# Graph attention layer with normalisation and a top-2 mixture-of-experts feed-forward

A Trainium2 kernel in raw Bass, and a series of changes to it. Each change is traced through the code, then its result is given.

The kernel builds five in-order instruction queues, `V`, `S`, `T`, `G` and `D`, and every cross-engine order is a named mark: a semaphore and the value it must reach. Phase A normalises 49 node tiles, multiplies them by `w_cat`, writes node rows to DRAM and keeps the destination terms in `tile_base`. Phase B takes the edges in 104 groups of 8 chunks, gathers source rows, forms the logits through one-hot matmuls, keeps a running maximum and adds weighted sums into `acc`. Phase C finishes the attention output and routes each node to two experts, and phase D runs 113 slot tiles through the expert layers. The regions of SBUF and the eight PSUM banks are reused from phase to phase, so a buffer is free only when its marks say so.

## The inputs

The reference program's inputs, by name, type and shape:

~~~text
x: float32 [6250, 256]
src: int32 [100000]
dst: int32 [100000]
L0_gnn_W: float32 [8, 256, 32]
L0_gnn_a_src: float32 [8, 32, 1]
L0_gnn_a_dst: float32 [8, 32, 1]
L0_ffn_gate_w: float32 [256, 16]
L0_ffn_gate_b: float32 [16]
L0_ffn_w1: float32 [16, 256, 512]
L0_ffn_b1: float32 [16, 512]
L0_ffn_w2: float32 [16, 512, 256]
L0_ffn_b2: float32 [16, 256]
L0_ffn_gamma: float32 [256]
L0_ffn_beta: float32 [256]
~~~

## The kernel

This version passes the check below. Parts that the changes do not touch are left out, as marked.

~~~python
from contextlib import ExitStack
import concourse.bass as bass
from concourse import mybir
from concourse.alu_op_type import AluOpType as ALU
ACT = mybir.ActivationFunctionType
AXIS_FREE = mybir.AxisListType.X
F32 = mybir.dt.float32
I32 = mybir.dt.int32
U32 = mybir.dt.uint32
P = 128
NODES = 6250
EDGES = 100000
HEADS, F_IN, F_OUT = 8, 256, 32
EXPERTS, HIDDEN, TOP_K = 16, 512, 2
LN_EPS = 1e-5
SUM_EPS = 1e-10
SLOPE = 0.2
FAR_BELOW = -1e30
EXP_TOP = 80.0
TILES = -(-NODES // P)
LAST_ROWS = NODES - (TILES - 1) * P
CHUNKS = -(-EDGES // P)
GROUP = 8
GROUPS = -(-(CHUNKS + TILES - 1) // GROUP)
STEPS = GROUPS * GROUP
STEP_BLOCKS = -(-STEPS // P)
ROW = F_IN + HEADS
AD = HEADS + 1
BATCH = 7
BATCHES = TILES // BATCH
SLOT_TILES = (NODES * TOP_K + EXPERTS * (P - 1)) // P
BLOCKS = EXPERTS * TILES
NO_ROW = 1 << 20
KC = F_IN // P
FC = HIDDEN // P
assert TILES % BATCH == 0 and SLOT_TILES <= P and ROW <= 512
class Marks:
    def __init__(self):
        self.at = {}
    def put(self, name, sem, value):
        assert name not in self.at, name
        self.at[name] = (sem, value)
class Queue:
    def __init__(self, marks, sem):
        self.marks, self.sem, self.count, self.items = marks, sem, 0, []
    def do(self, emit, name=None):
        if name is not None:
            self.count += 1
            self.marks.put(name, self.sem, self.count)
        self.items.append(("do", emit, self.sem if name is not None else None))
    def dma(self, emit, counter, name):
        counter[1] += 16
        if name is not None:
            self.marks.put(name, counter[0], counter[1])
        self.items.append(("dma", emit, counter[0]))
    def wait(self, *names):
        for name in names:
            self.items.append(("wait", name, None))
    def emit(self, eng):
        passed = {}
        for kind, what, sem in self.items:
            if kind == "wait":
                s, value = self.marks.at[what]
                if passed.get(s.name, 0) < value:
                    eng.wait_ge(s, value)
                    passed[s.name] = value
            else:
                ins = what(eng)
                if sem is not None:
                    ins.then_inc(sem, 16 if kind == "dma" else 1)
def build_program(nc, x, src, dst, w_gnn, a_src, a_dst, gate_w, gate_b, w1, b1, w2, b2, gamma, beta, out):
    ctx = ExitStack()
    with ctx:
        ctx.enter_context(nc.allow_non_contiguous_dma(reason="one dst per chunk, few and small"))
        def sb(name, shape, dt=F32):
            return ctx.enter_context(nc.sbuf_tensor(name, shape, dt))
        def dram(name, shape, dt=F32):
            return nc.dram_tensor(name, shape, dt, kind="Internal").ap()
        def sem(name):
            return ctx.enter_context(nc.semaphore(name))
        def counter(name):
            return [sem(name), 0]
# ... lines 83 to 92 left out
        region2 = sb("region2", [P, 7 * 1024 + 512])
        region3 = sb("region3", [P, 2 * STEPS + 24 * P])
        x_all = region0[:, 0:TILES * F_IN].rearrange("p (t f) -> p t f", f=F_IN)
        w1_sb = region0[:, :]
        w2_sb = region1[:, :]
        acc = region1[:, 0:TILES * ROW]
        acc_t = acc.rearrange("p (t c) -> p t c", c=ROW)
        over_chunks = region1[:, 0:10 * CHUNKS].rearrange("p (n c) -> p n c", c=CHUNKS)
        first_bc, delta_bc, iota_chunk, junk = [over_chunks[:, n, :] for n in range(4)]
        row_a, row_b, row_c, row_d = [over_chunks[0:1, n, :] for n in range(4, 8)]
        ends_i = over_chunks[0:1, 8:10, :].bitcast(I32)
        blank = region1[0:BLOCKS // BATCH, 10 * CHUNKS:10 * CHUNKS + BATCH * P].bitcast(I32)
        behind = TILES * ROW
        def next_behind(parts, width):
            nonlocal behind
            behind += width
            return region1[0:parts, behind - width:behind]
        rows_i = next_behind(P, 4 * P).rearrange("p (s m) -> p s m", m=P).bitcast(I32)
        rows_f = next_behind(P, 4 * P).rearrange("p (s m) -> p s m", m=P)
        w_cat = next_behind(P, KC * (ROW + HEADS)).rearrange("p (c m) -> p c m", c=KC)
        a_bc = next_behind(P, 2 * F_IN).rearrange("p (n f) -> p n f", n=2)
        b1_rows = next_behind(EXPERTS, HIDDEN)
        pad_i = next_behind(1, 2 * P).bitcast(I32)
        assert behind <= EXPERTS * FC * F_IN
        dloc = region3[:, 0:STEPS]
        src_idx = region3[:, STEPS:2 * STEPS].bitcast(U32)
        oh_base = 2 * STEPS
        onehot = region3[:, oh_base:oh_base + 16 * P].rearrange("p (s m) -> p s m", m=P)
        onehot_t = region3[:, oh_base + 16 * P:oh_base + 24 * P].rearrange("p (s m) -> p s m", m=P)
        b2_bc = region3[:, 0:EXPERTS * F_IN]
        cut = [0, TILES * EXPERTS, TILES * 8, TILES * 8, (TILES + 1) * EXPERTS]
        logits, top_v, top_i, base = [
            region3[:, sum(cut[:n + 1]):sum(cut[:n + 2])].rearrange("p (t e) -> p t e", e=e)
            for n, e in enumerate((EXPERTS, 8, 8, EXPERTS))]
        top_i = top_i.bitcast(U32)
        iota_row_i = sb("iota_row_i", [P, P], I32)
        iota_row = sb("iota_row", [P, P])
        iota_col_i = sb("iota_col_i", [P, 1], I32)
# ... lines 131 to 133 left out
        ones = sb("ones", [P, P])
        kcol_i = sb("kcol_i", [P, STEP_BLOCKS], I32)
        kcol = sb("kcol", [P, STEP_BLOCKS])
        step_c = sb("step_c", [P, STEP_BLOCKS])
        step_ci = sb("step_ci", [P, STEP_BLOCKS], U32)
        step_d = sb("step_d", [P, STEP_BLOCKS])
        step_t = sb("step_t", [P, STEP_BLOCKS])
        step_t128 = sb("step_t128", [P, STEP_BLOCKS])
        step_tc = sb("step_tc", [P, STEP_BLOCKS])
        tile_row = sb("tile_row", [1, STEP_BLOCKS * P], I32)
        tfirst = sb("tfirst", [1, GROUPS])
        tile_base = sb("tile_base", [P, TILES, AD])
        stats = sb("stats", [P, BATCH, 6])
        mean_var = sb("mean_var", [P, TILES, 2])
# ... lines 148 to 192 left out
        bank = [ctx.enter_context(nc.psum_tensor(f"bank{i}", [P, 512], F32)) for i in range(8)]
        marks = Marks()
        V = Queue(marks, sem("vector_done"))
        S = Queue(marks, sem("scalar_done"))
        T = Queue(marks, sem("tensor_done"))
        G = Queue(marks, sem("pool_done"))
        D = Queue(marks, sem("sync_done"))
        def copy_s(out_, in_):
            return lambda e: e.activation(out_, in_, ACT.Copy)
        ld = {n: counter(f"ld_{n}") for n in ("dstcopy", "srccopy", "ends", "wg", "gate", "b1")}
        D.dma(lambda e: e.dma_start(dst_pad[0:EDGES].rearrange("(a b) -> a b", a=16),
                                    dst.rearrange("(a b) -> a b", a=16)), ld["dstcopy"], None)
        D.dma(lambda e: e.dma_start(src_pad[0:EDGES].rearrange("(a b) -> a b", a=16),
                                    src.rearrange("(a b) -> a b", a=16)), ld["srccopy"], None)
        D.dma(lambda e: e.dma_start(ends_i[:, 0, :], dst.rearrange("(a n) -> a n", a=1)[:, 0:EDGES:P]),
              ld["ends"], None)
        D.dma(lambda e: e.dma_start(ends_i[:, 1, 0:CHUNKS - 1],
                                    dst.rearrange("(a n) -> a n", a=1)[:, P - 1:EDGES:P]), ld["ends"], None)
        D.dma(lambda e: e.dma_start(ends_i[:, 1, CHUNKS - 1:CHUNKS],
                                    dst.rearrange("(a n) -> a n", a=1)[:, EDGES - 1:EDGES]), ld["ends"], "ends")
        for c in range(KC):
            D.dma(lambda e, c=c: e.dma_start(w_cat[:, c, 0:F_IN].rearrange("p (h o) -> p h o", o=F_OUT),
                                             w_gnn[:, c * P:(c + 1) * P, :].rearrange("h p o -> p h o")),
                  ld["wg"], None)
        for n, a in enumerate((a_src, a_dst)):
            D.dma(lambda e, n=n, a=a: e.dma_start(
                a_bc[:, n, :], a.rearrange("h o x -> (x h o)").partition_broadcast(P)), ld["wg"], "wg" if n == 1 else None)
        xl = [counter(f"ld_x{q}") for q in range(BATCHES)]
        V.do(lambda e: e.memset(x_all[:, TILES - 1, :], 0.0), "x_tail")
        for q in range(BATCHES):
            full = BATCH if q < BATCHES - 1 else BATCH - 1
            r0 = q * BATCH * P
            D.dma(lambda e, q=q, full=full, r0=r0: e.dma_start(
                x_all[:, q * BATCH:q * BATCH + full, :],
                x[r0:r0 + full * P, :].rearrange("(t p) f -> p t f", p=P)), xl[q],
                ("x", q) if full == BATCH else None)
        D.wait("x_tail")
        D.dma(lambda e: e.dma_start(x_all[0:LAST_ROWS, TILES - 1, :], x[(TILES - 1) * P:NODES, :]),
# ... lines 231 to 234 left out
        G.do(lambda e: e.iota(iota_col_i[:, :], [[0, 1]], base=0, channel_multiplier=1))
        G.do(lambda e: e.iota(kcol_i[:, :], [[P, STEP_BLOCKS]], base=0, channel_multiplier=1))
        G.do(lambda e: e.iota(junk.bitcast(I32), [[1, CHUNKS]], base=0, channel_multiplier=0), "iotas")
        G.do(lambda e: e.memset(blank[:, :], NO_ROW), "blank")
# ... lines 239 to 242 left out
        S.dma(lambda e: e.dma_start(src_pad[EDGES:].rearrange("(a n) -> a n", a=1), pad_i[:, 0:tail]),
              ld["srccopy"], "src_pad")
        S.dma(lambda e: e.dma_start(dst_pad[EDGES:].rearrange("(a n) -> a n", a=1), pad_i[:, P:P + tail]),
              ld["dstcopy"], "dst_pad")
# ... lines 247 to 294 left out
        for n, to in enumerate((first_bc, delta_bc)):
            for b in range(2):
                lo, hi = b * 512, min(CHUNKS, b * 512 + 512)
                S.wait(("chunk_bc", n, b))
                S.do(copy_s(to[:, lo:hi], bank[2 * n + b][:, 0:hi - lo]), ("chunk_sb", n, b))
        V.wait(("chunk_sb", 1, 1))
# ... lines 301 to 307 left out
        for b in range(STEP_BLOCKS):
            V.do(lambda e, b=b: e.scalar_tensor_tensor(junk, iota_chunk, step_c[:, b:b + 1], delta_bc,
                                                       ALU.is_equal, ALU.mult,
                                                       accum_out=step_d[:, b:b + 1]), ("delta", b))
            V.wait(("delta", b))
        V.do(lambda e: e.tensor_tensor(step_t[:, :], step_d[:, :], kcol[:, :], ALU.add), "step_t")
        V.wait("step_t")
# ... lines 315 to 317 left out
        for n, col in enumerate((step_tc, step_t)):
            for b in range(STEP_BLOCKS):
                T.do(lambda e, n=n, b=b, col=col: e.transpose(
                    bank[2 * n + b // 4][0:1, (b % 4) * P:(b % 4 + 1) * P], col[:, b:b + 1], ident[:, :]),
                    ("tile_tr", n, b))
        V.wait(("tile_tr", 0, STEP_BLOCKS - 1))
        V.do(lambda e: e.tensor_copy(tile_row[:, 0:512], bank[0][0:1, :]))
        V.do(lambda e: e.tensor_copy(tile_row[:, 512:STEP_BLOCKS * P], bank[1][0:1, 0:STEP_BLOCKS * P - 512]),
             "tile_row")
        V.wait(("tile_tr", 1, STEP_BLOCKS - 1))
        half = 512 // GROUP
        V.do(lambda e: e.tensor_copy(tfirst[:, 0:half], bank[2][0:1, 0:512:GROUP]))
        V.do(lambda e: e.tensor_copy(tfirst[:, half:GROUPS], bank[3][0:1, 0:(GROUPS - half) * GROUP:GROUP]),
             "tfirst")
        rows_d = [counter(f"rows_dma{i}") for i in range(4)]
        for b in range(STEP_BLOCKS):
            if b == 0:
                G.wait("step_ci", "src_pad", "dst_pad")
            for n, table in enumerate((src_pad, dst_pad)):
                slot = 2 * (b % 2) + n
                if b >= 2:
                    G.wait(("rows_f", b - 2, n))
                G.dma(lambda e, b=b, slot=slot, table=table: e.indirect_dma_start(
                    rows_i[:, slot, :], None, table.rearrange("(c e) -> c e", e=P),
                    bass.IndirectOffsetOnAxis(step_ci[:, b:b + 1], 0)), rows_d[slot], ("rows", b, n))
        G.wait(("delta", STEP_BLOCKS - 1), "tfirst", ("chunk_bc", 1, 1), "table0")
        G.do(lambda e: e.memset(acc, 0.0), "acc0")
        for b in range(STEP_BLOCKS):
            for n in range(2):
                slot = 2 * (b % 2) + n
                V.wait(("rows", b, n))
                if b >= 2:
                    V.wait(("rows_tr", b - 2, n))
                if n == 0:
                    V.do(lambda e, slot=slot: e.tensor_copy(rows_f[:, slot, :], rows_i[:, slot, :]),
                         ("rows_f", b, n))
                else:
                    V.do(lambda e, slot=slot, b=b: e.tensor_scalar(
                        rows_f[:, slot, :], rows_i[:, slot, :], step_t128[:, b:b + 1], None, ALU.subtract),
# ... lines 357 to 360 left out
                elif b == 0:
                    T.wait("tfirst")
                T.do(lambda e, slot=slot: e.transpose(bank[slot][:, 0:P], rows_f[:, slot, :], ident[:, :]),
                     ("rows_tr", b, n))
                w = min(P, STEPS - b * P)
                to = (src_idx, dloc)[n][:, b * P:b * P + w]
                S.wait(("rows_tr", b, n))
                S.do(copy_s(to, bank[slot][:, 0:w]), ("rows_sb", b, n))
        tmp_a = region2[:, 7 * 1024:7 * 1024 + F_IN]
        for c in range(KC):
            for n in range(2):
                V.wait("wg")
                V.do(lambda e, c=c, n=n: e.tensor_tensor(tmp_a, w_cat[:, c, 0:F_IN], a_bc[:, n, :], ALU.mult),
                     ("wa", c, n))
                V.wait(("wa", c, n))
                V.do(lambda e, c=c, n=n: e.tensor_reduce(
                    w_cat[:, c, F_IN + HEADS * n:F_IN + HEADS * (n + 1)],
                    tmp_a.rearrange("p (h o) -> p h o", o=F_OUT), AXIS_FREE, ALU.add), ("w_cat", c, n))
                V.wait(("w_cat", c, n))
        xn_buf = region2[:, 0:1024].rearrange("p (s f) -> p s f", f=F_IN)
        xt_buf = region2[:, 1024:2048].rearrange("p (s f) -> p s f", f=F_IN)
        s_buf = region2[:, 2048:3072].rearrange("p (s f) -> p s f", f=F_IN)
        h_buf = region2[:, 3072:3072 + 8 * ROW].rearrange("p (s c) -> p s c", c=ROW)
        h_out = [counter(f"h_out{i}") for i in range(2)]
        s_out = [counter(f"s_out{i}") for i in range(4)]
        def rstd_of(tag, t0, n):
            V.wait((tag, "aggr", t0 + n - 1))
            V.do(lambda e: e.tensor_scalar(var_eps[:, t0:t0 + n], mean_var[:, t0:t0 + n, 1], LN_EPS, None,
                                           ALU.add), (tag, "var_eps", t0))
            S.wait((tag, "var_eps", t0))
            S.do(lambda e: e.activation(std[:, t0:t0 + n], var_eps[:, t0:t0 + n], ACT.Sqrt), (tag, "std", t0))
            V.wait((tag, "std", t0))
            V.do(lambda e: e.reciprocal(rstd[:, t0:t0 + n], std[:, t0:t0 + n]), (tag, "rstd", t0))
        def stats_of(tag, t, tile_ap):
            k = t % BATCH
            V.do(lambda e: e.bn_stats(stats[:, k, :], tile_ap), (tag, "stats", t))
            V.wait((tag, "stats", t))
            V.do(lambda e: e.bn_aggr(mean_var[:, t, :], stats[:, k, :]), (tag, "aggr", t))
        H_GROUP = 4
        def a_stats(q):
            V.wait(("x", q))
            for t in range(q * BATCH, (q + 1) * BATCH):
                stats_of("A", t, x_all[:, t, :])
            rstd_of("A", q * BATCH, BATCH)
        a_stats(0)
        T.wait(("w_cat", KC - 1, 1))
        for t in range(TILES):
# ... lines 408 to 425 left out
            if t == 0:
                T.wait(("rows_sb", STEP_BLOCKS - 1, 1))
            if t >= 2:
                T.wait(("A_xt", t - 2))
            for c in range(KC):
                T.do(lambda e, t=t, c=c, s4=s4: e.transpose(
                    bank[t % 2][:, c * P:(c + 1) * P], xn_buf[:, s4, c * P:(c + 1) * P], ident[:, :]),
                    ("A_tr", t) if c == KC - 1 else None)
            S.wait(("A_tr", t))
            if t >= 4:
                S.wait(("A_mm", t - 4))
            S.do(copy_s(xt_buf[:, s4, :], bank[t % 2][:, 0:F_IN]), ("A_xt", t))
            def a_matmul(t):
                s4 = t % 4
                T.wait(("A_xt", t))
                if t >= 2:
                    T.wait(("A_h", t - 2), ("A_ad", t - 2))
                for c in range(KC):
                    T.do(lambda e, t=t, c=c, s4=s4: e.matmul(
                        bank[2 + t % 2][:, 0:ROW + HEADS], xt_buf[:, s4, c * P:(c + 1) * P], w_cat[:, c, :],
                        start=(c == 0), stop=(c == KC - 1)), ("A_mm", t) if c == KC - 1 else None)
                s8 = t % 8
                S.wait(("A_mm", t))
                if t >= 8 and t % H_GROUP == 0:
                    S.wait(("h_out", t // H_GROUP - 2))
                S.do(copy_s(h_buf[:, s8, :], bank[2 + t % 2][:, 0:ROW]), ("A_h", t))
                S.do(copy_s(tile_base[:, t, 0:HEADS], bank[2 + t % 2][:, ROW:ROW + HEADS]), ("A_ad", t))
                if t % H_GROUP == H_GROUP - 1 or t == TILES - 1:
                    g = t // H_GROUP
                    n = t % H_GROUP + 1
                    D.wait(("A_h", t))
                    D.dma(lambda e, g=g, n=n: e.dma_start(
                        node_rows[g * H_GROUP * P:(g * H_GROUP + n) * P, :].rearrange("(t p) c -> p t c", p=P),
                        h_buf[:, (g % 2) * H_GROUP:(g % 2) * H_GROUP + n, :]), h_out[g % 2], ("h_out", g))
            if t >= 1:
                a_matmul(t - 1)
        a_matmul(TILES - 1)
        H_OUTS = (TILES - 1) // H_GROUP + 1
        T.wait("b1", ("A_h", TILES - 1), ("A_ad", TILES - 1))
        for f in range(FC):
            T.do(lambda e, f=f: e.transpose(bank[7][:, f * EXPERTS:(f + 1) * EXPERTS],
                                            b1_rows[:, f * P:(f + 1) * P], ident[0:EXPERTS, 0:EXPERTS]),
                 ("b1_tr", f))
        S.wait(("b1_tr", FC - 1))
        S.do(copy_s(b1_col[:, :, :].rearrange("p c e -> p (c e)"), bank[7][:, 0:FC * EXPERTS]), "b1_col")
        w1_ld = counter("ld_w1")
        D.wait(("A_xn", TILES - 1), ("A_s", TILES - 1))
        for e0 in range(0, EXPERTS, 4):
            for c in range(KC):
                D.dma(lambda e, e0=e0, c=c: e.dma_start(
                    w1_sb.rearrange("p (x c f) -> p x c f", c=KC, f=HIDDEN)[:, e0:e0 + 4, c, :],
                    w1[e0:e0 + 4, c * P:(c + 1) * P, :].rearrange("x p f -> p x f")), w1_ld,
                    "w1" if e0 + 4 == EXPERTS and c == KC - 1 else None)
        gathered = region2[:, 0:3 * GROUP * ROW].rearrange("p (s j c) -> p s j c", s=3, c=ROW)
        row_in = [counter(f"row_in{i}") for i in range(3)]
        for g in range(GROUPS):
            if g == 0:
                for i in (H_OUTS - 2, H_OUTS - 1):
                    G.wait(("h_out", i))
                G.wait(("rows_sb", STEP_BLOCKS - 1, 0))
                for t in range(TILES - 4, TILES):
                    G.wait(("s_out", t))
                G.wait(("A_mm", TILES - 1))
            if g >= 3:
                G.wait(("agg", g - 3, GROUP - 1))
            for j in range(GROUP):
                k = g * GROUP + j
                G.dma(lambda e, g=g, j=j, k=k: e.indirect_dma_start(
                    gathered[:, g % 3, j, :], None, node_rows,
                    bass.IndirectOffsetOnAxis(src_idx[:, k:k + 1], 0)), row_in[g % 3],
                    ("row_in", g) if j == GROUP - 1 else None)
        TR_BANKS, Z_BANKS, M_BANK, AGG_BANKS = (0, 1), (2, 3), 4, (5, 6, 7)
        def b_onehot(g):
            if g == 0:
                V.wait(("rows_sb", STEP_BLOCKS - 1, 1))
            if g >= 2:
                V.wait(("agg", g - 2, GROUP - 1))
            for j in range(GROUP):
                k = g * GROUP + j
                V.do(lambda e, g=g, j=j, k=k: e.tensor_scalar(
                    onehot[:, (g % 2) * GROUP + j, :], iota_row[:, :], dloc[:, k:k + 1], None, ALU.is_equal),
                    ("onehot", g, j) if j % 4 == 3 else None)
        def b_transposes(g):
            for half in range(2):
                T.wait(("onehot", g, half * 4 + 3))
                if g >= 1:
                    T.wait(("oh_t", g - 1, half))
                for j in range(half * 4, half * 4 + 4):
                    T.do(lambda e, g=g, j=j, half=half: e.transpose(
                        bank[TR_BANKS[half]][:, (j % 4) * P:(j % 4 + 1) * P],
                        onehot[:, (g % 2) * GROUP + j, :], ident[:, :]),
                        ("oh_tr", g, half) if j % 4 == 3 else None)
                S.wait(("oh_tr", g, half))
                if g >= 1:
                    S.wait(("ad_mm", g - 1))
                S.do(copy_s(onehot_t[:, half * 4:half * 4 + 4, :].rearrange("p s m -> p (s m)"),
                            bank[TR_BANKS[half]][:, :]), ("oh_t", g, half))
        def b_attn_dst(g):
            T.wait(("oh_t", g, 1))
            if g == 0:
                T.wait("tile_row", "inits", ("A_ad", TILES - 1))
            if g >= 2:
                T.wait(("z_add", g - 2), ("cap", g - 2))
            def emit(e, g=g):
                _, tiles = nc.values_load_multi_w_load_instructions(
                    tile_row[0:1, g * GROUP:(g + 1) * GROUP], engines=[mybir.EngineType.PE], min_val=0,
                    max_val=TILES - 1, skip_runtime_bounds_check_because="the value was clamped on chip")
                flat = tile_base[:, :, :].rearrange("p t c -> p (t c)")
                for j in range(GROUP):
                    ins = e.matmul(bank[Z_BANKS[g % 2]][:, j * AD:(j + 1) * AD], onehot_t[:, j, :],
                                   flat[:, bass.ds(tiles[j] * AD, AD)], start=True, stop=True)
                return ins
            T.do(emit, ("ad_mm", g))
            S.wait(("ad_mm", g))
            if g >= 2:
                S.wait(("z_cap", g - 2))
            S.do(lambda e, g=g: e.activation(
                cap[:, g % 2, :],
                bank[Z_BANKS[g % 2]][:, 0:GROUP * AD].rearrange("p (j c) -> p j c", c=AD)[:, :, HEADS],
                ACT.Copy, bias=FAR_BELOW, scale=-2.0 * FAR_BELOW), ("cap", g))
        def b_logits(g):
            zg = z[:, g % 2, :, :]
            V.wait(("row_in", g), ("cap", g))
            if g >= 2:
                V.wait(("p", g - 2))
            V.do(lambda e: e.tensor_tensor(
                zg, bank[Z_BANKS[g % 2]][:, 0:GROUP * AD].rearrange("p (j c) -> p j c", c=AD)[:, :, 0:HEADS],
                gathered[:, g % 3, :, F_IN:ROW], ALU.add), ("z_add", g))
            V.wait(("z_add", g))
            V.do(lambda e: e.scalar_tensor_tensor(zg, zg, SLOPE, zg, ALU.mult, ALU.max), ("z_relu", g))
            V.wait(("z_relu", g), ("cap", g))
            V.do(lambda e: e.tensor_tensor(zg, zg, cap[:, g % 2, :].unsqueeze(2).broadcast_to(
                [P, GROUP, HEADS]), ALU.min), ("z_cap", g))
            V.wait(("z_cap", g))
            if g >= 2:
                V.wait(("max_tr", g - 2))
            V.do(lambda e: e.tensor_reduce(zmax[:, g % 2:g % 2 + 1], zg.rearrange("p j h -> p (j h)"),
                                           AXIS_FREE, ALU.max), ("zmax", g))
        def b_max_tr(g):
            T.wait(("zmax", g))
            if g >= 1:
                T.wait(("gmax", g - 1))
            T.do(lambda e: e.transpose(bank[M_BANK][0:1, 0:P], zmax[:, g % 2:g % 2 + 1], ident[:, :]),
                 ("max_tr", g))
        def b_max(g):
            V.wait(("max_tr", g))
            V.do(lambda e: e.tensor_reduce(gmax[:, g % 2:g % 2 + 1], bank[M_BANK][0:1, 0:P], AXIS_FREE,
                                           ALU.max), ("gmax", g))
            V.wait(("gmax", g))
            V.do(lambda e: e.tensor_tensor(run_max[:, g + 1:g + 2], run_max[:, g:g + 1],
                                           gmax[:, g % 2:g % 2 + 1], ALU.max), ("run_max", g))
        def b_max_bc(g):
            T.wait(("run_max", g))
            if g >= 1:
                T.wait(("neg_max", g - 1))
            T.do(lambda e: e.matmul(bank[M_BANK][:, P + 8:P + 9], ones[0:1, :], run_max[:, g + 1:g + 2],
                                    start=True, stop=True), ("max_bc", g))
        def b_exp(g):
            S.wait(("max_bc", g))
            S.do(lambda e: e.activation(neg_max[:, g + 1:g + 2], bank[M_BANK][:, P + 8:P + 9], ACT.Copy,
                                        scale=-1.0), ("neg_max", g))
            S.wait(("neg_max", g), ("z_cap", g))
            S.do(lambda e: e.activation(gathered[:, g % 3, :, F_IN:ROW], z[:, g % 2, :, :], ACT.Exp,
                                        bias=neg_max[:, g + 1:g + 2]), ("p", g))
            S.do(lambda e: e.activation(fall[:, g:g + 1], neg_max[:, g:g + 1], ACT.Exp, scale=-1.0,
                                        bias=neg_max[:, g + 1:g + 2]), ("fall", g))
        def b_weigh(g):
            V.wait(("p", g))
            for half in range(2):
                js = slice(half * 4, half * 4 + 4)
                hv = gathered[:, g % 3, js, 0:F_IN].rearrange("p j (h o) -> p j h o", o=F_OUT)
                pv = gathered[:, g % 3, js, F_IN:ROW].unsqueeze(3).broadcast_to([P, 4, HEADS, F_OUT])
                V.do(lambda e, hv=hv, pv=pv: e.tensor_tensor(hv, hv, pv, ALU.mult), ("weigh", g, half))
        def b_aggregate(g):
            for j in range(GROUP):
                k = g * GROUP + j
                T.wait(("weigh", g, j // 4))
                if k >= 3:
                    T.wait(("add", (k - 3) // GROUP, (k - 3) % GROUP))
                T.do(lambda e, g=g, j=j, k=k: e.matmul(
                    bank[AGG_BANKS[k % 3]][:, 0:ROW], onehot[:, (g % 2) * GROUP + j, :],
                    gathered[:, g % 3, j, :], start=True, stop=True), ("agg", g, j))
        def b_add(g):
            V.wait(("fall", g))
            if g == 0:
                V.wait("acc0", "tile_row", "t_done")
            regs = {}
            def load(e, g=g):
                _, regs[g] = nc.values_load_multi_w_load_instructions(
                    tile_row[0:1, g * GROUP:(g + 1) * GROUP], engines=[mybir.EngineType.DVE], min_val=0,
                    max_val=TILES - 1, skip_runtime_bounds_check_because="the value was clamped on chip")
            V.do(load)
            for j in range(GROUP):
                k = g * GROUP + j
                V.wait(("agg", g, j))
                if k >= 1:
                    V.wait(("add", (k - 1) // GROUP, (k - 1) % GROUP))
                def emit(e, g=g, j=j, k=k):
                    rows = acc[:, bass.ds(regs[g][j] * ROW, ROW)]
                    new = bank[AGG_BANKS[k % 3]][:, 0:ROW]
                    if j == 0:
                        return e.scalar_tensor_tensor(rows, rows, fall[:, g:g + 1], new, ALU.mult, ALU.add)
                    return e.tensor_tensor(rows, rows, new, ALU.add)
                V.do(emit, ("add", g, j))
        V.wait(("delta", STEP_BLOCKS - 1))
        V.do(lambda e: e.memset(zmax[:, :], FAR_BELOW), "t_done")
        b_onehot(0)
        b_transposes(0)
        b_attn_dst(0)
# ... lines 635 to 649 left out
        LAST = ("add", GROUPS - 1, GROUP - 1)
        T.wait("tfirst", LAST)
        T.do(lambda e: e.matmul(bank[0][:, 0:GROUPS], ones[0:1, :], tfirst[:, :], start=True, stop=True),
             "tfirst_bc")
# ... lines 654 to 691 left out
        def rows_of(table, q):
            return table[q * BATCH * P:(q + 1) * BATCH * P, :].rearrange("(t p) f -> p t f", p=P)
        def c_load(q):
            if q == 0:
                D.wait(("agg", GROUPS - 1, GROUP - 1))
            if q >= 2:
                D.wait(("x1_out", q - 2))
            D.dma(lambda e: e.dma_start(s_all[:, q % 2, :, :], rows_of(x_plus_xn, q)), s_in[q % 2], ("s_in", q))
        def c_residual(q):
            for t in range(q * BATCH, (q + 1) * BATCH):
                hv = acc_t[:, t, 0:F_IN].rearrange("p (h o) -> p h o", o=F_OUT)
                if t == 0:
                    V.wait("rsum")
                V.do(lambda e, t=t, hv=hv: e.tensor_tensor(
                    hv, hv, rsum[:, t, :].unsqueeze(2).broadcast_to([P, HEADS, F_OUT]), ALU.mult), ("C_gat", t))
                G.wait(("C_gat", t), ("s_in", q))
                G.do(lambda e, t=t, q=q: e.tensor_tensor(acc_t[:, t, 0:F_IN], acc_t[:, t, 0:F_IN],
                                                         s_all[:, q % 2, t % BATCH, :], ALU.add), ("C_x1", t))
# ... lines 710 to 816 left out
        def c_scatter(q):
            G.wait(("C_pos", q), "table0", "dest")
            for t in range(q * BATCH, (q + 1) * BATCH):
                rows = P if t < TILES - 1 else LAST_ROWS
                for k in range(TOP_K):
                    G.dma(lambda e, t=t, k=k, rows=rows: e.indirect_dma_start(
                        slot_table, bass.IndirectOffsetOnAxis(pos_i[0:rows, k, t:t + 1], 0),
                        dest_i[0:rows, t, k:k + 1], None), table_dma,
                        ("table", t) if k == TOP_K - 1 else None)
# ... lines 826 to 902 left out
        XG = 4
        at = 0
        def take(n, w):
            nonlocal at
            v = region2[:, at:at + n * w].rearrange("p (s f) -> p s f", f=w)
            at += n * w
            return v
# ... lines 910 to 915 left out
        def d_gather(j):
            if j == 0:
                G.wait("token")
                for q in (BATCHES - 2, BATCHES - 1):
                    G.wait(("y_out", q), ("x1_out", q))
            if j >= XG:
                G.wait(("D_xtr", j - XG))
            G.dma(lambda e: e.indirect_dma_start(xg_buf[:, j % XG, :], None, y0_rows,
                                                 bass.IndirectOffsetOnAxis(token_u[:, j:j + 1], 0)),
                  xg_in[j % XG], ("xg", j))
        def d_scatter(j):
            G.wait(("D_y", j))
            G.dma(lambda e: e.indirect_dma_start(
                choice_rows, bass.IndirectOffsetOnAxis(dest_u[:, j:j + 1], 0), y_buf[:, j % 3, :], None,
                bounds_check=NODES * TOP_K - 1, oob_is_err=False), yb_out[j % 3], ("yb_out", j))
        X_BANKS, HID_BANKS, HIDT_BANKS, Y_BANKS = (0, 1), (2, 3), (4, 5), (6, 7)
        def d_xtr(j):
            T.wait(("xg", j))
            if j == 0:
                T.wait("dest_u", "expert_row")
            if j >= 2:
                T.wait(("D_xt", j - 2))
            for c in range(KC):
                T.do(lambda e, c=c: e.transpose(bank[X_BANKS[j % 2]][:, c * P:(c + 1) * P],
                                                xg_buf[:, j % XG, c * P:(c + 1) * P], ident[:, :]),
                     ("D_xtr", j) if c == KC - 1 else None)
            S.wait(("D_xtr", j))
            if j >= 2:
                S.wait(("D_l1", j - 2))
            S.do(copy_s(xgt_buf[:, j % 2, :], bank[X_BANKS[j % 2]][:, 0:F_IN]), ("D_xt", j))
        def expert_of(e, j, kind):
            _, (v,) = nc.values_load_multi_w_load_instructions(
                expert_row[0:1, j:j + 1], engines=[kind], min_val=0, max_val=EXPERTS - 1,
                skip_runtime_bounds_check_because="the value was clamped on chip")
            return v
        def d_layer1(j):
            T.wait(("D_xt", j))
            if j == 0:
                T.wait("w1")
            if j >= 2:
                T.wait(("D_hid", j - 2))
            def emit(e):
                x_ = expert_of(e, j, mybir.EngineType.PE)
                for c in range(KC):
                    ins = e.matmul(bank[HID_BANKS[j % 2]][:, :], xgt_buf[:, j % 2, c * P:(c + 1) * P],
                                   flat_w1[:, bass.ds(x_ * (KC * HIDDEN) + c * HIDDEN, HIDDEN)],
                                   start=(c == 0), stop=(c == KC - 1))
                return ins
            T.do(emit, ("D_l1", j))
            V.wait(("D_l1", j))
            if j >= 2:
                V.wait(("D_htr", j - 2))
            V.do(lambda e: e.tensor_copy(hid_buf[:, j % 2, :], bank[HID_BANKS[j % 2]][:, :]), ("D_hid", j))
        def d_hidden(j):
            T.wait(("D_hid", j))
            if j >= 2:
                T.wait(("D_ht", j - 2))
            for f in range(FC):
                T.do(lambda e, f=f: e.transpose(bank[HIDT_BANKS[j % 2]][:, f * P:(f + 1) * P],
                                                hid_buf[:, j % 2, f * P:(f + 1) * P], ident[:, :]),
                     ("D_htr", j) if f == FC - 1 else None)
            S.wait(("D_htr", j))
            if j == 0:
                S.wait("expert_row", "b1_col")
            if j >= 2:
                S.wait(("D_l2", j - 2))
            def emit(e):
                x_ = expert_of(e, j, mybir.EngineType.Activation)
                flat_b1 = b1_col[:, :, :].rearrange("p c e -> p (c e)")
                for f in range(FC):
                    ins = e.activation(hidt_buf[:, j % 2, f * P:(f + 1) * P],
                                       bank[HIDT_BANKS[j % 2]][:, f * P:(f + 1) * P], ACT.Relu,
                                       bias=flat_b1[:, bass.ds(x_ + f * EXPERTS, 1)])
                return ins
            S.do(emit, ("D_ht", j))
        def d_layer2(j):
            T.wait(("D_ht", j))
            if j == 0:
                T.wait("w2")
            if j >= 2:
                T.wait(("D_y", j - 2))
            def emit(e):
                x_ = expert_of(e, j, mybir.EngineType.PE)
                for f in range(FC):
                    ins = e.matmul(bank[Y_BANKS[j % 2]][:, 0:F_IN], hidt_buf[:, j % 2, f * P:(f + 1) * P],
                                   flat_w2[:, bass.ds(x_ * (FC * F_IN) + f * F_IN, F_IN)],
                                   start=(f == 0), stop=(f == FC - 1))
                return ins
            T.do(emit, ("D_l2", j))
            V.wait(("D_l2", j))
            if j == 0:
                V.wait("b2", "expert_row")
            if j >= 3:
                V.wait(("yb_out", j - 3))
            def emit_y(e):
                x_ = expert_of(e, j, mybir.EngineType.DVE)
                return e.tensor_tensor(y_buf[:, j % 3, :], bank[Y_BANKS[j % 2]][:, 0:F_IN],
                                       b2_bc[:, bass.ds(x_ * F_IN, F_IN)], ALU.add)
            V.do(emit_y, ("D_y", j))
        for j in range(XG - 1):
            d_gather(j)
        d_xtr(0)
        for i in range(SLOT_TILES + 2):
            if i < SLOT_TILES:
                d_layer1(i)
            if 1 <= i <= SLOT_TILES:
                d_hidden(i - 1)
            if i + 1 < SLOT_TILES:
                d_xtr(i + 1)
            if i >= 2:
                d_layer2(i - 2)
            if i + XG - 1 < SLOT_TILES:
                d_gather(i + XG - 1)
            if i >= 2:
                d_scatter(i - 2)
        n_e = BATCH * F_IN
        e_slot = [region0[:, s * 4 * n_e:(s + 1) * 4 * n_e] for s in range(2)]
        e_y0 = [v[:, 0:n_e].rearrange("p (t f) -> p t f", f=F_IN) for v in e_slot]
# ... lines 1034 to 1038 left out
        for q in range(BATCHES):
            s = q % 2
            full = BATCH if q < BATCHES - 1 else BATCH - 1
            t0 = q * BATCH
            if q == 0:
                D.wait(("D_l1", SLOT_TILES - 1))
            if q >= 2:
                D.wait(("out", q - 2), ("E_g", t0 - BATCH - 1))
            D.dma(lambda e, q=q, s=s: e.dma_start(e_y0[s], rows_of(y0_rows, q)), e_in[s], None)
            D.dma(lambda e, q=q, s=s: e.dma_start(e_x1[s], rows_of(x1_beta, q)), e_in[s], ("e_in", q))
            if q == 0:
                for j in range(SLOT_TILES - 3, SLOT_TILES):
                    D.wait(("yb_out", j))
            D.dma(lambda e, q=q, s=s, full=full, t0=t0: e.dma_start(
# ... lines 1053 to 1102 left out
        def _(eng):
            D.emit(eng)
        @block.scalar
        def _(eng):
            S.emit(eng)
        @block.gpsimd
        def _(eng):
            G.emit(eng)
        @block.tensor
        def _(eng):
            T.emit(eng)
        @block.vector
        def _(eng):
            V.emit(eng)
_INS = ["x", "src", "dst", "L0_gnn_W", "L0_gnn_a_src", "L0_gnn_a_dst", "L0_ffn_gate_w", "L0_ffn_gate_b",
        "L0_ffn_w1", "L0_ffn_b1", "L0_ffn_w2", "L0_ffn_b2", "L0_ffn_gamma", "L0_ffn_beta"]
def kernel(**inputs):
# ... lines 1120 to 1125 left out
    for name in _INS:
        a = _np.ascontiguousarray(inputs[name])
        arrays[f"in_{name}"] = a
        args.append(nc.dram_tensor(f"in_{name}", a.shape, _mybir.dt.from_np(a.dtype), kind="ExternalInput").ap())
    args.append(nc.dram_tensor("out", (NODES, F_IN), _mybir.dt.float32, kind="ExternalOutput").ap())
# ... lines 1131 to 1134 left out
~~~

## The check

Each version is built for the chip and then run in the instruction-level simulator with its race detector on. The run must end, and the outputs must be finite and agree with the reference within bounds. A version can fail by a data race (a PSUM bank conflict among them), a semaphore race, a deadlock, NaN or inf, wrong values, a read of memory that it has not written, or a refusal by the build. The simulator fills memory that was never written with NaN and refuses most reads of bytes that still belong to an earlier tile.

## Change 1, to the kernel above

~~~diff
--- before.py
+++ after.py
@@ -1015,13 +1015,14 @@
         for j in range(XG - 1):
             d_gather(j)
         d_xtr(0)
+        d_xtr(1)
         for i in range(SLOT_TILES + 2):
             if i < SLOT_TILES:
                 d_layer1(i)
             if 1 <= i <= SLOT_TILES:
                 d_hidden(i - 1)
-            if i + 1 < SLOT_TILES:
-                d_xtr(i + 1)
+            if i + 2 < SLOT_TILES:
+                d_xtr(i + 2)
             if i >= 2:
                 d_layer2(i - 2)
             if i + XG - 1 < SLOT_TILES:
~~~

The change issues `d_xtr(1)` before the expert loop and has iteration `i` call `d_xtr(i + 2)` in place of `d_xtr(i + 1)`. Two things are to be checked: whether each slot of `xgt_buf` and each bank of `X_BANKS` is free before the earlier `d_xtr` refills it, and whether the in-order queues can still satisfy every `xg`, `D_xt` and `D_l1` wait.

`xgt_buf` and `X_BANKS` are both indexed by `j % 2`. In iteration `i`, `d_xtr(i + 2)` refills the bank of tile `i`. Its `T.wait(("D_xt", j - 2))` is `("D_xt", i)`, the copy that emptied that bank. Its own copy refills slot `i % 2` behind `("D_l1", i)`, the matmuls that read tile `i` there, queued at the top of the same iteration. `d_xtr(1)` follows `d_xtr(0)` in `T`, hence its waits for `"dest_u"` and `"expert_row"`, and waits for `("xg", 1)`, whose gather stands behind `G.wait("token")`.

The mark `("xg", i + 2)` comes from a gather queued before the loop for tile 2, and in iteration `i - 1` after that. From `i = 2` on, that gather waits for `("D_xtr", i - 2)`, queued in iteration `i - 4` or before the loop. `("D_xt", i)`, needed by `d_layer1(i)`, was queued in iteration `i - 2` or before the loop. Each of these waits names work queued earlier, so no circle forms. Tiles 0, 1 and 2 to 112 are each transposed once, all 113.

Verdict: it passes the check.

Result: the version passed the check.

## Change 2, to the kernel above

~~~diff
--- before.py
+++ after.py
@@ -216,7 +216,7 @@
                   ld["wg"], None)
         for n, a in enumerate((a_src, a_dst)):
             D.dma(lambda e, n=n, a=a: e.dma_start(
-                a_bc[:, n, :], a.rearrange("h o x -> (x h o)").partition_broadcast(P)), ld["wg"], "wg" if n == 1 else None)
+                a_bc[:, n, :], a.rearrange("h o x -> (x h o)").partition_broadcast(P)), ld["wg"], f"wg{n}")
         xl = [counter(f"ld_x{q}") for q in range(BATCHES)]
         V.do(lambda e: e.memset(x_all[:, TILES - 1, :], 0.0), "x_tail")
         for q in range(BATCHES):
@@ -369,7 +369,7 @@
         tmp_a = region2[:, 7 * 1024:7 * 1024 + F_IN]
         for c in range(KC):
             for n in range(2):
-                V.wait("wg")
+                V.wait(f"wg{n}")
                 V.do(lambda e, c=c, n=n: e.tensor_tensor(tmp_a, w_cat[:, c, 0:F_IN], a_bc[:, n, :], ALU.mult),
                      ("wa", c, n))
                 V.wait(("wa", c, n))
@@ -449,7 +449,9 @@
                 if t >= 8 and t % H_GROUP == 0:
                     S.wait(("h_out", t // H_GROUP - 2))
                 S.do(copy_s(h_buf[:, s8, :], bank[2 + t % 2][:, 0:ROW]), ("A_h", t))
-                S.do(copy_s(tile_base[:, t, 0:HEADS], bank[2 + t % 2][:, ROW:ROW + HEADS]), ("A_ad", t))
+                V.wait(("A_mm", t))
+                V.do(lambda e, t=t: e.tensor_copy(tile_base[:, t, 0:HEADS],
+                                                  bank[2 + t % 2][:, ROW:ROW + HEADS]), ("A_ad", t))
                 if t % H_GROUP == H_GROUP - 1 or t == TILES - 1:
                     g = t // H_GROUP
                     n = t % H_GROUP + 1
@@ -494,7 +496,7 @@
                     gathered[:, g % 3, j, :], None, node_rows,
                     bass.IndirectOffsetOnAxis(src_idx[:, k:k + 1], 0)), row_in[g % 3],
                     ("row_in", g) if j == GROUP - 1 else None)
-        TR_BANKS, Z_BANKS, M_BANK, AGG_BANKS = (0, 1), (2, 3), 4, (5, 6, 7)
+        TR_BANKS, Z_BANK, M_BANK, AGG_BANKS = (0, 1), 2, 3, (4, 5, 6, 7)
         def b_onehot(g):
             if g == 0:
                 V.wait(("rows_sb", STEP_BLOCKS - 1, 1))
@@ -521,35 +523,37 @@
                 S.do(copy_s(onehot_t[:, half * 4:half * 4 + 4, :].rearrange("p s m -> p (s m)"),
                             bank[TR_BANKS[half]][:, :]), ("oh_t", g, half))
         def b_attn_dst(g):
+            zo = (g % 2) * GROUP * AD
             T.wait(("oh_t", g, 1))
             if g == 0:
                 T.wait("tile_row", "inits", ("A_ad", TILES - 1))
             if g >= 2:
                 T.wait(("z_add", g - 2), ("cap", g - 2))
-            def emit(e, g=g):
+            def emit(e, g=g, zo=zo):
                 _, tiles = nc.values_load_multi_w_load_instructions(
                     tile_row[0:1, g * GROUP:(g + 1) * GROUP], engines=[mybir.EngineType.PE], min_val=0,
                     max_val=TILES - 1, skip_runtime_bounds_check_because="the value was clamped on chip")
                 flat = tile_base[:, :, :].rearrange("p t c -> p (t c)")
                 for j in range(GROUP):
-                    ins = e.matmul(bank[Z_BANKS[g % 2]][:, j * AD:(j + 1) * AD], onehot_t[:, j, :],
+                    ins = e.matmul(bank[Z_BANK][:, zo + j * AD:zo + (j + 1) * AD], onehot_t[:, j, :],
                                    flat[:, bass.ds(tiles[j] * AD, AD)], start=True, stop=True)
                 return ins
             T.do(emit, ("ad_mm", g))
             S.wait(("ad_mm", g))
             if g >= 2:
                 S.wait(("z_cap", g - 2))
-            S.do(lambda e, g=g: e.activation(
+            S.do(lambda e, g=g, zo=zo: e.activation(
                 cap[:, g % 2, :],
-                bank[Z_BANKS[g % 2]][:, 0:GROUP * AD].rearrange("p (j c) -> p j c", c=AD)[:, :, HEADS],
+                bank[Z_BANK][:, zo:zo + GROUP * AD].rearrange("p (j c) -> p j c", c=AD)[:, :, HEADS],
                 ACT.Copy, bias=FAR_BELOW, scale=-2.0 * FAR_BELOW), ("cap", g))
         def b_logits(g):
+            zo = (g % 2) * GROUP * AD
             zg = z[:, g % 2, :, :]
-            V.wait(("row_in", g), ("cap", g))
+            V.wait(("row_in", g), ("ad_mm", g))
             if g >= 2:
                 V.wait(("p", g - 2))
             V.do(lambda e: e.tensor_tensor(
-                zg, bank[Z_BANKS[g % 2]][:, 0:GROUP * AD].rearrange("p (j c) -> p j c", c=AD)[:, :, 0:HEADS],
+                zg, bank[Z_BANK][:, zo:zo + GROUP * AD].rearrange("p (j c) -> p j c", c=AD)[:, :, 0:HEADS],
                 gathered[:, g % 3, :, F_IN:ROW], ALU.add), ("z_add", g))
             V.wait(("z_add", g))
             V.do(lambda e: e.scalar_tensor_tensor(zg, zg, SLOPE, zg, ALU.mult, ALU.max), ("z_relu", g))
@@ -600,10 +604,10 @@
             for j in range(GROUP):
                 k = g * GROUP + j
                 T.wait(("weigh", g, j // 4))
-                if k >= 3:
-                    T.wait(("add", (k - 3) // GROUP, (k - 3) % GROUP))
+                if k >= 4:
+                    T.wait(("add", (k - 4) // GROUP, (k - 4) % GROUP))
                 T.do(lambda e, g=g, j=j, k=k: e.matmul(
-                    bank[AGG_BANKS[k % 3]][:, 0:ROW], onehot[:, (g % 2) * GROUP + j, :],
+                    bank[AGG_BANKS[k % 4]][:, 0:ROW], onehot[:, (g % 2) * GROUP + j, :],
                     gathered[:, g % 3, j, :], start=True, stop=True), ("agg", g, j))
         def b_add(g):
             V.wait(("fall", g))
@@ -622,7 +626,7 @@
                     V.wait(("add", (k - 1) // GROUP, (k - 1) % GROUP))
                 def emit(e, g=g, j=j, k=k):
                     rows = acc[:, bass.ds(regs[g][j] * ROW, ROW)]
-                    new = bank[AGG_BANKS[k % 3]][:, 0:ROW]
+                    new = bank[AGG_BANKS[k % 4]][:, 0:ROW]
                     if j == 0:
                         return e.scalar_tensor_tensor(rows, rows, fall[:, g:g + 1], new, ALU.mult, ALU.add)
                     return e.tensor_tensor(rows, rows, new, ALU.add)
~~~

The change splits the `wg` mark, moves the `A_ad` copy to the vector queue, puts both `z` halves in one `Z_BANK`, and rotates aggregation over four banks. Two things are to be checked: whether `ad_mm` writes and `cap` and `z_add` reads can safely share `Z_BANK`, and whether the `wg0` value of `ld["wg"]` proves that the loads it stands for have landed.

`GROUP * AD` is 72, so `zo` puts even groups in columns 0 to 71 and odd groups in columns 72 to 143 of bank 2. `cap` on the scalar queue and `z_add` on the vector queue each wait for `("ad_mm", g)`. At `g = 0` neither waits for the other, so two engines read one bank unordered. `A_h` and `A_ad` form another such pair. Both faults come later in execution than the second place, because `T.wait(("w_cat", KC - 1, 1))` precedes every `A_mm`, and `w_cat` is completed behind the `wg0` wait.

`ld["wg"]` is raised by four DMAs of 16, queued on `D` with no wait between them: two into `w_cat`, two into `a_bc`. `wg0` is 48 and the total is 64. The Trainium skill, "DMA: Bandwidth & Descriptors", states that a DMA's engines finish independently and that a later DMA's increments can fill an earlier one's count. 15 + 15 + 15 + 3 is 48 with one engine still outstanding on the first `w_cat` load. The first `tensor_tensor` can then read `w_cat[:, 0, 0:F_IN]` before all of it has landed.

Verdict: it fails with a semaphore race.

Result: the version failed with a semaphore race.

~~~text
SemaphoreRace: DVE (I-27932) waits for semaphore $108 ld_wg >= 48, which can be met by SP (I-57) (incremented it to 16), SP (I-58) (incremented it to 32), SP (I-59) (incremented it to 48) and also by SP (I-58) (incremented it to 32), SP (I-59) (incremented it to 48), SP (I-60) (incremented it to 64): on hardware the wait may pass after either.
~~~

## Change 3, to the kernel above

This one passes the check and is taken as given; later changes start from it.

~~~diff
--- before.py
+++ after.py
@@ -521,12 +521,13 @@
                 S.do(copy_s(onehot_t[:, half * 4:half * 4 + 4, :].rearrange("p s m -> p (s m)"),
                             bank[TR_BANKS[half]][:, :]), ("oh_t", g, half))
         def b_attn_dst(g):
+            zo = (g % 2) * GROUP * AD
             T.wait(("oh_t", g, 1))
             if g == 0:
                 T.wait("tile_row", "inits", ("A_ad", TILES - 1))
             if g >= 2:
                 T.wait(("z_add", g - 2), ("cap", g - 2))
-            def emit(e, g=g):
+            def emit(e, g=g, zo=zo):
                 _, tiles = nc.values_load_multi_w_load_instructions(
                     tile_row[0:1, g * GROUP:(g + 1) * GROUP], engines=[mybir.EngineType.PE], min_val=0,
                     max_val=TILES - 1, skip_runtime_bounds_check_because="the value was clamped on chip")
~~~

## Change 4, on top of change 3

~~~diff
--- before.py
+++ after.py
@@ -494,7 +494,7 @@
                     gathered[:, g % 3, j, :], None, node_rows,
                     bass.IndirectOffsetOnAxis(src_idx[:, k:k + 1], 0)), row_in[g % 3],
                     ("row_in", g) if j == GROUP - 1 else None)
-        TR_BANKS, Z_BANKS, M_BANK, AGG_BANKS = (0, 1), (2, 3), 4, (5, 6, 7)
+        TR_BANKS, Z_BANK, M_BANK, AGG_BANKS = (0, 1), 2, 3, (4, 5, 6, 7)
         def b_onehot(g):
             if g == 0:
                 V.wait(("rows_sb", STEP_BLOCKS - 1, 1))
@@ -533,24 +533,25 @@
                     max_val=TILES - 1, skip_runtime_bounds_check_because="the value was clamped on chip")
                 flat = tile_base[:, :, :].rearrange("p t c -> p (t c)")
                 for j in range(GROUP):
-                    ins = e.matmul(bank[Z_BANKS[g % 2]][:, j * AD:(j + 1) * AD], onehot_t[:, j, :],
+                    ins = e.matmul(bank[Z_BANK][:, zo + j * AD:zo + (j + 1) * AD], onehot_t[:, j, :],
                                    flat[:, bass.ds(tiles[j] * AD, AD)], start=True, stop=True)
                 return ins
             T.do(emit, ("ad_mm", g))
             S.wait(("ad_mm", g))
             if g >= 2:
                 S.wait(("z_cap", g - 2))
-            S.do(lambda e, g=g: e.activation(
+            S.do(lambda e, g=g, zo=zo: e.activation(
                 cap[:, g % 2, :],
-                bank[Z_BANKS[g % 2]][:, 0:GROUP * AD].rearrange("p (j c) -> p j c", c=AD)[:, :, HEADS],
+                bank[Z_BANK][:, zo:zo + GROUP * AD].rearrange("p (j c) -> p j c", c=AD)[:, :, HEADS],
                 ACT.Copy, bias=FAR_BELOW, scale=-2.0 * FAR_BELOW), ("cap", g))
         def b_logits(g):
+            zo = (g % 2) * GROUP * AD
             zg = z[:, g % 2, :, :]
-            V.wait(("row_in", g), ("cap", g))
+            V.wait(("row_in", g), ("ad_mm", g))
             if g >= 2:
                 V.wait(("p", g - 2))
             V.do(lambda e: e.tensor_tensor(
-                zg, bank[Z_BANKS[g % 2]][:, 0:GROUP * AD].rearrange("p (j c) -> p j c", c=AD)[:, :, 0:HEADS],
+                zg, bank[Z_BANK][:, zo:zo + GROUP * AD].rearrange("p (j c) -> p j c", c=AD)[:, :, 0:HEADS],
                 gathered[:, g % 3, :, F_IN:ROW], ALU.add), ("z_add", g))
             V.wait(("z_add", g))
             V.do(lambda e: e.scalar_tensor_tensor(zg, zg, SLOPE, zg, ALU.mult, ALU.max), ("z_relu", g))
@@ -601,10 +602,10 @@
             for j in range(GROUP):
                 k = g * GROUP + j
                 T.wait(("weigh", g, j // 4))
-                if k >= 3:
-                    T.wait(("add", (k - 3) // GROUP, (k - 3) % GROUP))
+                if k >= 4:
+                    T.wait(("add", (k - 4) // GROUP, (k - 4) % GROUP))
                 T.do(lambda e, g=g, j=j, k=k: e.matmul(
-                    bank[AGG_BANKS[k % 3]][:, 0:ROW], onehot[:, (g % 2) * GROUP + j, :],
+                    bank[AGG_BANKS[k % 4]][:, 0:ROW], onehot[:, (g % 2) * GROUP + j, :],
                     gathered[:, g % 3, j, :], start=True, stop=True), ("agg", g, j))
         def b_add(g):
             V.wait(("fall", g))
@@ -623,7 +624,7 @@
                     V.wait(("add", (k - 1) // GROUP, (k - 1) % GROUP))
                 def emit(e, g=g, j=j, k=k):
                     rows = acc[:, bass.ds(regs[g][j] * ROW, ROW)]
-                    new = bank[AGG_BANKS[k % 3]][:, 0:ROW]
+                    new = bank[AGG_BANKS[k % 4]][:, 0:ROW]
                     if j == 0:
                         return e.scalar_tensor_tensor(rows, rows, fall[:, g:g + 1], new, ALU.mult, ALU.add)
                     return e.tensor_tensor(rows, rows, new, ALU.add)
~~~

The change places both `z` halves in one `Z_BANK` at offset `zo`, moves `M_BANK`, rotates aggregation over four banks, and has `z_add` wait for `ad_mm` instead of `cap`. Two things are to be checked: whether each bank of `AGG_BANKS` has been read by its `add` before it is rewritten, and whether `ad_mm`, `cap` and `z_add` can safely share `Z_BANK`.

`AGG_BANKS` now names banks 4 to 7, and chunk `k` writes `bank[AGG_BANKS[k % 4]]`. The bank's previous tenant is chunk `k - 4`, read by its `add`, and `T` waits for exactly that mark when `k >= 4`. `b_add` reads with the same `k % 4`, so this rotation holds.

`Z_BANK` is bank 2, with the half of group `g` at `zo`, 0 or 72. After `("ad_mm", 0)` the scalar queue's `cap` reads columns 8, 17 and so on, and the vector queue's `z_add` reads the other eight of every nine. In the version it starts from, `z_add` waited for `("cap", g)`; now `V.wait(("row_in", g), ("ad_mm", g))` leaves that out. At `g = 0` the waits for `z_cap` and `p` do not apply, and the gathers behind `row_in` wait for marks of earlier work, none of them `cap`. The wait for `("cap", g)` before `z_cap` comes after the read. The Trainium skill, "PSUM — Partial Sum Buffer", counts a ScalarE read against a VectorE read of one bank and quadrant as a collision, so `cap` and `z_add` race on bank 2.

Verdict: it fails with a data race.

Result: the version failed with a data race.

~~~text
PsumBankConflict: PSUM bank conflict (core 0): DVE READ(bank2) and the earlier Activation READ(bank2) both use PSUM bank 2, partitions 0-31, and nothing orders them: the earlier instruction is Activation instruction #185 and engine DVE is only synchronized with Activation instructions through #184. Two engines may not access one 2048-byte PSUM bank within the same 32-partition quadrant at the same time, reads included and whether or not their bytes overlap (here partitions 0-127 on Activation and 0-127 on DVE): the bank is one single-ported RAM per partition and the hardware does not arbitrate. On trn2 the NEFF runs to completion and NRT reports TRAINIUM_NC_ERROR_TYPE_PSUM_COLLISION (NRT_EXEC_COMPLETED_WITH_ERR, code 1004), a colliding read can return corrupted data and a colliding Activation or DVE write is mostly dropped; measured for every pairing of a PE write, an Activation read or write and a DVE read or write in one block, clean across quadrants and across banks. Order the two with a semaphore wait, or put them on different banks. (neuron-cc's scheduler fences such pairs, in a pass concourse does not run; Tile serializes the accesses to each PSUM bank.)
[cut]
~~~
